# A change to a kernel

A Trainium2 kernel in raw Bass for eight cores. Each change is traced through the code before it is run; then its result is given, and at the end why.

## The inputs

From the reference program:

~~~python
kernel_name = 'mk_sandwich_d1_jaxref_1024_491c61'
def setup_inputs(seed: int = 0):
    np.random.seed(seed)
    _w = jnp.asarray
    def _L0_attn_setup():
        import jax, jax.numpy as jnp
        import numpy as np
        HEADS = 8
        K_SIZE = 64
        key = jax.random.key(seed)
        k1, k2, k3, k4 = jax.random.split(key, 4)
        B, C, D = (4, 2048, 1024)
        return {'x': jax.random.normal(k1, (B, C, D), dtype=jnp.float32), 'Mq': jax.random.normal(k2, (D, HEADS * K_SIZE), dtype=jnp.float32) * 0.02, 'Mk': jax.random.normal(k3, (D, HEADS * K_SIZE), dtype=jnp.float32) * 0.02, 'Mv': jax.random.normal(k4, (D, 1024), dtype=jnp.float32) * 0.02}
    _L0_attn_in = _L0_attn_setup()
    def _L0_ffn_setup():
        import jax, jax.numpy as jnp
        import numpy as np
        DIM = 1024
        HIDDEN = 3072
        SCALE = 1.0 / 127.0
        def _dequant(w_int, dtype):
            return w_int.astype(dtype) * jnp.asarray(SCALE, dtype)
        key = jax.random.key(seed)
        k_x, k_g, k_u, k_d = jax.random.split(key, 4)
        x = jax.random.normal(k_x, (4, 2048, DIM), dtype=jnp.float32)
        w_gate = jax.random.randint(k_g, (HIDDEN, DIM), -127, 128, dtype=jnp.int32)
        w_up = jax.random.randint(k_u, (HIDDEN, DIM), -127, 128, dtype=jnp.int32)
        w_down = jax.random.randint(k_d, (DIM, HIDDEN), -127, 128, dtype=jnp.int32)
        return {'x': x, 'w_gate': w_gate, 'w_up': w_up, 'w_down': w_down}
    _L0_ffn_in = _L0_ffn_setup()
    _d = {
        "L0_attn_x": _L0_attn_in["x"],
        "L0_attn_Mq": _L0_attn_in["Mq"],
        "L0_attn_Mk": _L0_attn_in["Mk"],
        "L0_attn_Mv": _L0_attn_in["Mv"],
        "L0_ffn_w_gate": _L0_ffn_in["w_gate"],
        "L0_ffn_w_up": _L0_ffn_in["w_up"],
        "L0_ffn_w_down": _L0_ffn_in["w_down"],
    }
    _x0 = _d["L0_attn_x"]
    _d["L0_attn_x"] = jax.random.normal(jax.random.fold_in(jax.random.key(seed), 1), (16, 2048, 1024), dtype=_x0.dtype)
    del _x0
    return _d
~~~

## The kernel

This version passes the check below. Parts that the changes do not touch are left out, as marked.

~~~python
import numpy as np
from collections import namedtuple
from contextlib import ExitStack
import concourse.bass as bass
import concourse.mybir as mybir
from concourse.bass_utils import run_bass_kernel_spmd
from concourse.alu_op_type import AluOpType
F32 = mybir.dt.float32
BF16 = mybir.dt.bfloat16
I32 = mybir.dt.int32
AF = mybir.ActivationFunctionType
AL = AluOpType
NB = 2
D = 1024
HID = 3072
NHT = 24
NBLK = 8
NKT = 256
ROW = 1088
EPS = 1e-5
EPS4 = 1e-5 * (254.0 * 127.0 * 127.0) ** 2
LEAD = 42
WD_EARLY = 10
SLOTS_PER_BLK = 32
Slot = namedtuple("Slot", "kind T blk which i g j c bank before eng count")
def slot_order():
    def tp(T):
        return ("tp", T, T // 4, None, None, None, None, None)
    def qk(blk, which, i):
        return ("qk", None, blk, which, i, None, None, None)
    def qkn(blk, which, i, g):
        return ("qkn", None, blk, which, i, g, None, None)
    def val(blk, j, c):
        return ("v", None, blk, None, None, None, j, c)
    ahead = [tp(T) for T in range(4)]
    ahead += [qk(0, w, i) for w in range(2) for i in range(4)]
    ahead += [tp(4), tp(5)]
    halves = [[qkn(1, w, i, g) for w in range(2) for i in range(4)] for g in range(2)]
    ahead += halves[0][:6] + [tp(6)] + halves[0][6:7] + [tp(7)] + halves[0][7:] + halves[1]
    n = 0
    for blk in range(2):
        for c in range(2):
            for j in range(4):
                if n in (8, 10, 12, 14):
                    ahead.append(tp(4 + n // 2))
                ahead.append(val(blk, j, c))
                n += 1
    for blk in (2, 3):
        keys = [qk(blk, w, i) for w in range(2) for i in range(4)]
        vals = [val(blk, j, c) for j in range(4) for c in range(2)]
        for u, unit in enumerate(keys + vals if blk == 2 else vals + keys):
            if u % 4 == 2:
                ahead.append(tp(4 * (blk + 1) + u // 4))
            ahead.append(unit)
    units = []
    for part in ((4, 5), (6,), (7,)):
        units += [qk(blk, w, i) for blk in part for w in range(2) for i in range(4)]
        units += [val(blk, j, c) for blk in part for j in range(4) for c in range(2)]
    turn_at = {u: 20 + i for i, u in enumerate((1, 3, 5, 6, 25, 27, 29, 30, 33, 37, 41, 45))}
    steps, at = [], 0
    turned2 = 0
    for K in range(LEAD):
        upto = 64 * (K + 1) // LEAD
        step = []
        for u in range(at, upto):
            step.append(units[u])
            if u in turn_at:
                step.append(tp(turn_at[u]))
        if turned2 < 4 and K == (30, 32, 39, 40)[turned2]:
            step.insert(1, ("tp2", turned2, None, None, None, None, None, None))
# ... lines 71 to 74 left out
def slot_table():
    ahead, steps = slot_order()
    table, last, count = [], {}, {"dve": 0, "act": 0}
    def add(what, bank, eng):
        count[eng] += 1
        table.append(Slot(*what, bank, last.get(bank), eng, count[eng]))
        last[bank] = len(table) - 1
    n = k = 0
    for what in ahead:
        if what[0] == "tp":
            add(what, 4 + k % 4, "dve")
            k += 1
# ... lines 87 to 91 left out
    for step in steps:
        first = len(table)
        turns = any(what[0] in ("tp", "tp2") for what in step)
        for k, what in enumerate(step):
            two = not turns and len(step) > 1
            eng = "dve" if what[0] in ("tp", "tp2") or two and k == 0 else "act"
            add(what, 2 + n % 2, eng)
            n += 1
        of_step.append(range(first, len(table)))
    return table, len(ahead), of_step, [last[b] for b in (0, 1)], [last[b] for b in range(4, 8)]
SLOTS, NAHEAD, STEP_SLOTS, LAST_O, LAST_S = slot_table()
NSLOT = len(SLOTS)
TP_AT = {s.T: p for p, s in enumerate(SLOTS) if s.kind == "tp"}
TP2_AT = {s.T: p for p, s in enumerate(SLOTS) if s.kind == "tp2"}
FIRST_V = {s.blk: p for p, s in reversed(list(enumerate(SLOTS))) if s.kind == "v"}
LAST_UNIT = {s.blk: p for p, s in enumerate(SLOTS) if s.kind not in ("tp", "tp2")}
DIRECT = (8, 22)
def v_loads(K, c):
    return sum(k >= DIRECT[c] for k in range(K % 6, K + 1, 6))
def qk_slots(blk, which):
    return [p for p, s in enumerate(SLOTS) if s.blk == blk and s.which == which]
def v_slots(pair, half):
    return [p for p, s in enumerate(SLOTS) if s.kind == "v" and s.blk // 2 == pair and s.j % 2 == half]
STATS_AT, NORM_AT = {}, {}
for _T in range(32):
# ... lines 117 to 121 left out
    else:
        _s, _n = TP_AT[_T] - 5, TP_AT[_T] - 2
    STATS_AT.setdefault(_s, []).append(_T)
    NORM_AT.setdefault(_n, []).append(_T)
LN_EVEN = {18: [("stat", 0, 0)], 19: [("stat", 0, 1)], 20: [("stat", 1, 0), ("var", None, 0)],
           21: [("stat", 1, 1), ("var", None, 1)], 22: [("res", None, 0)], 23: [("res", None, 1)],
           24: [("st3", None, 0)], 25: [("st3", None, 1), ("out", None, 0)], 26: [("out", None, 1)]}
LN_ODD = {18: [("stat", 0, 0), ("stat", 0, 1)],
# ... lines 130 to 132 left out
TURN_EVEN, TURN_ODD = {26: 0, 27: 1}, {23: 0, 24: 1}
SCALE_EVEN, SCALE_ODD = {21: (0,), 22: (1,)}, {20: (0, 1)}
def group_of(K):
    G = (K - 18) // 16
    return (G, K - 16 * G) if 0 <= G < 16 else (None, None)
def ln_steps(K):
    G, off = group_of(K)
    return [] if G is None else [(G, *step) for step in (LN_EVEN, LN_ODD)[G % 2].get(off, [])]
def ln_scales(K):
    G, off = group_of(K)
    return [] if G is None else [(G, d) for d in (SCALE_EVEN, SCALE_ODD)[G % 2].get(off, ())]
def turn_of(K):
    G, off = group_of(K)
    d = None if G is None else (TURN_EVEN, TURN_ODD)[G % 2].get(off)
    return None if d is None or G < 2 else 2 * G + d
def av_of(K):
    if not 4 <= K < NKT + 4:
        return []
    lo = 4 * (K // 4 - 1) + 2 * (K % 2)
    return [(lo, K % 4 // 2), (lo + 1, K % 4 // 2)]
def av_count(K, c):
    return 8 * (K // 4) + 4 * c + K % 4 + 1
def unload_of(K):
    if K < 6 or K > NKT + 4 or K % 2:
        return None
    return (K // 4 - 1, 0) if K % 4 == 2 else (K // 4 - 2, 1)
def build():
    nc = bass.Bass("TRN2", target_bir_lowering=False, dynamic_dma_scratch_size=16384)
    x_hbm = nc.dram_tensor("x", [NB, 2048, D], F32, kind="ExternalInput").ap()
    mq_hbm = nc.dram_tensor("mq", [D, 512], F32, kind="ExternalInput").ap()
    mk_hbm = nc.dram_tensor("mk", [D, 512], F32, kind="ExternalInput").ap()
    mv_hbm = nc.dram_tensor("mv", [D, D], F32, kind="ExternalInput").ap()
    gu_hbm = nc.dram_tensor("gu", [NHT, 128, 2048], I32, kind="ExternalInput").ap()
    wd_hbm = nc.dram_tensor("wd", [NHT, 128, 1024], I32, kind="ExternalInput").ap()
    out_hbm = nc.dram_tensor("out", [NB, 2048, D], F32, kind="ExternalOutput").ap()
    gu_bf = nc.dram_tensor("gu_bf", [NHT, 128, 2, ROW], BF16, kind="Internal").ap()
    qk_d = nc.dram_tensor("qk_d", [16, 128, 2048], BF16, kind="Internal").ap()
    v_d = nc.dram_tensor("v_d", [2 * NB, 2, 128, 4096], BF16, kind="Internal").ap()
    es = ExitStack()
    def sb(name, shape, dt, scope=es):
        return scope.enter_context(nc.sbuf_tensor(name, shape, dt))
    def pt(name, shape, dt):
        return es.enter_context(nc.psum_tensor(name, shape, dt))
    def sem(name):
        return es.enter_context(nc.semaphore(name))
    q_xl = [sem(f"q_xl{i}") for i in range(4)]
    q_w = [sem(f"q_w{i}") for i in range(6)]
    q_qks = [sem(f"q_qks{i}") for i in range(NBLK)]
    q_vs = [sem(f"q_vs{i}") for i in range(4)]
    q_qk = [sem(f"q_qk{i}") for i in range(2)]
    q_v = [sem(f"q_v{i}") for i in range(12)]
    q_x1 = [sem(f"q_x1{i}") for i in range(8)]
    q_conv = [sem(f"q_conv{i}") for i in range(NHT)]
    q_wgu = [sem(f"q_wgu{i}") for i in range(4)]
    q_wd = sem("q_wd")
    q_out = [sem(f"q_out{i}") for i in range(8)]
    pe_slot, pe_s, pe_av = sem("pe_slot"), sem("pe_s"), sem("pe_av")
    pe_gate, pe_up, pe_dn, pe_x2 = sem("pe_gate"), sem("pe_up"), sem("pe_dn"), sem("pe_x2")
    act_xn, act_ev, act_exp, act_tanh = sem("act_xn"), sem("act_ev"), sem("act_exp"), sem("act_tanh")
    act_sc2, act_half, act_sc4 = sem("act_sc2"), sem("act_half"), sem("act_sc4")
    dve_const, dve_chain = sem("dve_const"), sem("dve_chain")
    dve_varA, dve_varB, dve_varC = sem("dve_varA"), sem("dve_varB"), sem("dve_varC")
    dve_ev, dve_rs, dve_vs = sem("dve_ev"), sem("dve_rs"), [sem("dve_vs0"), sem("dve_vs1")]
    dve_unl, dve_res2, dve_x2, dve_x2T = sem("dve_unl"), sem("dve_res2"), sem("dve_x2"), sem("dve_x2T")
    dve_stt, dve_h, dve_half, dve_res4 = sem("dve_stt"), sem("dve_h"), sem("dve_half"), sem("dve_res4")
    pool_io, pool_rs = sem("pool_io"), sem("pool_rs")
    pool_A, pool_B, pool_C = sem("pool_A"), sem("pool_B"), sem("pool_C")
    ev_sem = {"dve": dve_ev, "act": act_ev}
    mhalf = sb("mhalf", [128, 2], F32)
    ident = sb("ident", [128, 128], BF16)
    warm = sb("warm", [128, 1], F32)
    bnB = sb("bnB", [128, 96], F32)
    mvB = sb("mvB", [128, 16], F32)
    vfB = sb("vfB", [128, 8], F32)
    rsB = sb("rsB", [128, 8], F32)
    nbB = sb("nbB", [128, 8], F32)
    bnC = sb("bnC", [128, 24], F32)
    mvC = sb("mvC", [128, 4], F32)
    vfC = sb("vfC", [128, 2], F32)
    rsC = sb("rsC", [128, 2], F32)
    nbC = sb("nbC", [128, 2], F32)
    accx = sb("accx", [128, 16], F32)
    rsx = sb("rsx", [128, 16], F32)
    E = sb("E", [128, 10 * 1024], BF16)
    vt = [sb(f"vt{i}", [128, 512], BF16) for i in range(12)]
    qk = sb("qk", [128, 2 * 3072], BF16)
    x1 = [sb(f"x1_{i}", [128, 1024], F32) for i in range(4)]
    y2 = [sb(f"y2_{i}", [128, 1024], F32) for i in range(3)]
    x2 = [sb(f"x2_{i}", [128, 1024], BF16) for i in range(2)]
    x2T = [sb("x2T0", [128, 8 * 512], BF16)]
    ramp = ExitStack()
    io_p = sb("io_p", [128, 128], F32, ramp)
    io_c = sb("io_c", [128, 128], F32, ramp)
    bnA = sb("bnA", [128, 48], F32, ramp)
    mvA = sb("mvA", [128, 8], F32, ramp)
    vfA = sb("vfA", [128, 4], F32, ramp)
    rsA = sb("rsA", [128, 4], F32, ramp)
    nbA = sb("nbA", [128, 4], F32, ramp)
    xl = [sb(f"xl{i}", [128, 1024], F32, ramp) for i in range(4)]
    xn = [sb(f"xn{i}", [128, 1024], BF16, ramp) for i in range(4)]
    wq = sb("wq", [128, 8 * 512], BF16, ramp)
    wk = sb("wk", [128, 8 * 512], BF16, ramp)
    wv = sb("wv", [128, 8 * 1024], BF16, ramp)
    xnT = [sb(f"xnT{i}", [128, 8 * 512], BF16, ramp) for i in range(2)]
    vst = [sb(f"vst{i}", [128, 4096], BF16, ramp) for i in range(4)]
    qst = [sb(f"qst{i}", [128, 2048], BF16, ramp) for i in range(2)]
    kst = [sb(f"kst{i}", [128, 2048], BF16, ramp) for i in range(2)]
    ramp.close()
    th = sb("th", [128, 512], F32)
    wgu = [sb(f"wgu{i}", [128, 2048], BF16) for i in range(4)]
    wd = sb("wd_sb", [128, NHT * 1024], BF16)
    hT = sb("hT", [128, NHT * 512], BF16)
    y4 = [sb(f"y4_{i}", [128, 1024], F32) for i in range(2)]
    x1 += [sb(f"x1_{i}", [128, 1024], F32) for i in range(4, 8)]
    x2T += [sb("x2T1", [128, 8 * 512], BF16)]
    with ExitStack() as early:
        turned = [early.enter_context(nc.psum_tensor(f"tp{i}", [128, 1024], BF16)) for i in range(8)]
    O = [pt(f"O{i}", [128, 512], F32) for i in range(2)]
    F = [pt(f"F{i}", [128, 512], F32) for i in range(2)]
    S = pt("S", [128, 2048], F32)
    BANKS = O + F
    def gate_bank(n, ht):
        return O[0] if n == NBLK - 1 and ht % 2 else F[0]
    def xnT_part(T):
        return bass.AP(xnT[T // 4 % 2], 128 * (T % 4), [[4096, 128], [512, 8], [1, 128]])
    def x2T_part(n):
        return bass.AP(x2T[n // 4 % 2], 128 * (n % 4), [[4096, 128], [512, 8], [1, 128]])
    def x_tile(T):
        return x1[T] if T < 4 else xl[T % 4]
    def v_slot(K, c):
        return 6 * c + K % 6
    def y2_half(G, c, d):
        return y2[(2 * G + c) % 3][:, 512 * d:512 * (d + 1)]
    def copied_to(s):
        if s.kind == "tp":
            return xnT_part(s.T), turned[s.bank][:, :]
        if s.kind == "tp2":
            return x2T_part(s.T), turned[s.bank][:, :]
        if s.kind == "v":
            st = vst[2 * (s.blk // 2 % 2) + s.j % 2]
            return (bass.AP(st, 2048 * s.c + 256 * (s.blk % 2) + 128 * (s.j // 2),
                            [[4096, 128], [512, 4], [1, 128]]), BANKS[s.bank][:, :])
        if s.blk == 0:
            return (bass.AP(qk, 1024 * s.which + 256 * s.i, [[6144, 128], [3072, 2], [1, 256]]),
                    BANKS[s.bank][:, :])
        st = (qst, kst)[s.which][s.blk % 2]
        if s.kind == "qkn":
            lo = 1024 * s.g + 256 * s.i
            return st[:, lo:lo + 256], BANKS[s.bank][:, 0:256]
        return bass.AP(st, 256 * s.i, [[2048, 128], [1024, 2], [1, 256]]), BANKS[s.bank][:, :]
    def wait_copied(eng, slots):
        for who in ("dve", "act"):
            n = max([SLOTS[p].count for p in slots if SLOTS[p].eng == who], default=0)
            if n:
                eng.wait_ge(ev_sem[who], n)
    def wait_staging(eng, s):
        if s.kind in ("qk", "qkn") and s.blk >= 3:
            eng.wait_ge(q_qks[s.blk - 2], 32)
        if s.kind == "v" and s.blk >= 4:
            eng.wait_ge(dve_vs[s.blk // 2 % 2], DIRECT[s.blk // 2 % 2])
            eng.wait_ge(q_vs[2 * (s.blk // 2 % 2) + s.j % 2], 16)
    def wait_ramp(eng):
        eng.wait_ge(pe_slot, NSLOT)
        for blk in (6, 7):
            eng.wait_ge(q_qks[blk], 32)
        for i in range(4):
            eng.wait_ge(q_vs[i], 32)
    def ffn_of(s):
        return s // SLOTS_PER_BLK, s % SLOTS_PER_BLK
    with nc.Block("main") as block:
        @block.tensor
        def _(t):
            t.wait_ge(dve_const, 3)
            def slot_ready(p):
                s = SLOTS[p]
                if s.before is not None:
                    wait_copied(t, [s.before])
                if s.kind == "tp":
                    t.wait_ge(act_xn, s.T + 1)
                elif s.kind == "tp2":
                    t.wait_ge(dve_x2, s.T + 1)
                elif s.kind == "qkn":
                    wait_copied(t, [TP_AT[4 * s.blk + 2 * s.g + j] for j in range(2)])
                elif s.kind == "qk":
                    wait_copied(t, [TP_AT[4 * s.blk + j] for j in range(4)])
                else:
                    wait_copied(t, [TP_AT[4 * s.blk + s.j]])
                    t.wait_ge(q_w[4 + s.c], 16)
            def turn(bank, tile):
                for dt in range(8):
                    mm = t.transpose(bank[:, 128 * dt:128 * (dt + 1)], tile[:, 128 * dt:128 * (dt + 1)],
                                     ident[:, :])
                return mm
            def turn_x2(n, u, m):
                t.wait_ge(dve_x2, n + 1)
                if u <= NHT:
                    t.wait_ge(dve_h, NHT * (m // 8) + u)
                elif u % 2 == 0:
                    t.wait_ge(dve_half, m // 2)
                else:
                    t.wait_ge(act_half, m // 2 + 1)
                turn(turned[2 if u > NHT and u % 2 else 3], x2[n % 2]).then_inc(pe_x2, 1)
            def slot(p):
                s = SLOTS[p]
                slot_ready(p)
                if s.kind == "tp2":
                    return turn(turned[s.bank], x2[s.T % 2]).then_inc(pe_slot, 1)
                if s.kind == "tp":
                    return turn(turned[s.bank], xn[s.T % 4]).then_inc(pe_slot, 1)
                bank = BANKS[s.bank]
                for dt in range(8):
                    if s.kind == "v":
                        lo = 512 * dt + 128 * s.j
                        mm = t.matmul(bank[:, :], xnT[s.blk % 2][:, lo:lo + 128],
                                      wv[:, 1024 * dt + 512 * s.c:1024 * dt + 512 * (s.c + 1)],
                                      start=dt == 0, stop=dt == 7)
                    else:
                        w, lo = (wq, wk)[s.which], 512 * dt + 128 * s.i
                        at, n = (512 * dt, 512) if s.kind == "qk" else (512 * dt + 256 * s.g, 256)
                        mm = t.matmul(bank[:, 0:n], w[:, lo:lo + 128], xnT[s.blk % 2][:, at:at + n],
                                      start=dt == 0, stop=dt == 7)
                mm.then_inc(pe_slot, 1)
            def block0(which, rows, half):
                w, p = (wq, wk)[which], 4 + 4 * which
                at, n = (0, 512) if half is None else (256 * half, 256)
                for dt in rows:
                    if dt % 4 == 0:
                        t.wait_ge(q_w[2 * which + dt // 4], 16)
                    for i in range(4):
                        if dt == 0:
                            wait_copied(t, [s for s in (SLOTS[p + i].before,) if s is not None])
                        mm = t.matmul(BANKS[SLOTS[p + i].bank][:, at:at + n],
                                      w[:, 512 * dt + 128 * i:512 * dt + 128 * (i + 1)],
                                      xnT[0][:, 512 * dt + at:512 * dt + at + n],
                                      start=dt == 0 and not half, stop=dt == 7 and half != 0)
                        if dt == 7 and half != 0:
                            mm.then_inc(pe_slot, 1)
            def warm_up(n):
                for _ in range(n):
                    t.matmul(S[:, 1536:2048], ident[:, :], vt[0][:, :], start=True, stop=True)
# ... lines 373 to 426 left out
            def up(n, ht):
                i = NHT * n + ht
                if ht:
                    t.wait_ge(dve_h, i)
                elif n:
                    t.wait_ge(dve_half, 4 * n)
                for dt in range(8):
                    mm = t.matmul(F[1][:, :], wgu[i % 4][:, 1024 + 128 * dt:1024 + 128 * (dt + 1)],
                                  x2T[n % 2][:, 512 * dt:512 * (dt + 1)], start=dt == 0, stop=dt == 7)
                mm.then_inc(pe_up, 1)
# ... lines 437 to 458 left out
            slot(1)
            wait_copied(t, [TP_AT[0], TP_AT[1]])
            block0(0, range(4), 0)
            slot(2)
            slot(3)
            block0(0, range(4, 8), 0)
            wait_copied(t, [TP_AT[2], TP_AT[3]])
            block0(0, range(8), 1)
            block0(1, range(8), None)
            for p in range(12, NAHEAD):
                slot(p)
            for K in range(LEAD):
                av = av_of(K)
                for k, p in enumerate(STEP_SLOTS[K]):
                    slot(p)
                    if p + 1 in STEP_SLOTS[K] and SLOTS[p + 1].kind in ("qk", "v") and av:
                        values(*av.pop(0))
                for K_, c in av:
                    values(K_, c)
                scores(K)
            for s in range(SLOTS_PER_BLK * NBLK):
                K = s + LEAD
                n, u = ffn_of(s)
                av = av_of(K)
                if turn_of(K - 1) and u > NHT:
                    t.wait_ge(dve_x2T, turn_of(K - 1) - 3)
                if turn_of(K):
                    turn_x2(turn_of(K), u, 8 * n + max(u - NHT, 0))
                if u < NHT:
                    gate(n, u)
                else:
                    down(n, (u - NHT) // 2, u % 2, 0)
                if av:
                    values(*av[0])
                if u < NHT and turn_of(K):
                    t.wait_ge(dve_x2T, turn_of(K) - 3)
                if u < NHT:
                    up(n, u)
                else:
                    down(n, (u - NHT) // 2, u % 2, 1)
                if av:
                    values(*av[1])
                if K < NKT:
                    scores(K)
        @block.scalar
        def _(a):
            a.wait_ge(dve_const, 1)
            a.activation(warm[:, :], mhalf[:, 0:1], AF.Identity, bias=mhalf[:, 1:2], scale=mhalf[:, 0:1])
            def normalize(T):
                if T >= 4:
                    a.wait_ge(pe_slot, TP_AT[T - 4] + 1)
                a.wait_ge(pool_A, T + 1)
                a.activation(xn[T % 4][:, :], x_tile(T)[:, :], AF.Identity, bias=nbA[:, T % 4:T % 4 + 1],
                             scale=rsA[:, T % 4:T % 4 + 1]).then_inc(act_xn, 1)
            def load_x(T):
                a.dma_start(xl[T % 4][:, :],
                            x_hbm[T // 16, 128 * (T % 16):128 * (T % 16 + 1), :]).then_inc(q_xl[T % 4], 16)
            def copy_slot(p):
                for T in NORM_AT.get(p, []):
                    normalize(T)
                    if 12 <= T + 4 < 32:
                        a.wait_ge(act_xn, T + 1)
                        load_x(T + 4)
                s = SLOTS[p]
                if s.eng == "act":
                    dst, src = copied_to(s)
                    wait_staging(a, s)
                    a.wait_ge(pe_slot, p + 1)
                    a.copy(dst, src).then_inc(act_ev, 1)
            def exponential(K):
                if not 0 <= K < NKT:
                    return
                to = bass.AP(E, 1024 * (K % 4), [[10240, 128], [1024 * (4 + K % 6 - K % 4), 2], [1, 1024]])
                a.wait_ge(pe_s, K + 1)
                a.activation(to, S[:, :], AF.Exp, scale=0.125,
                             accum_out=accx[:, K % 16:K % 16 + 1]).then_inc(act_exp, 1)
            def scale2(G, d):
                s = 2 * (G % 2) + d
                a.wait_ge(pool_B, 4 * G + d + 1)
                for c in range(2):
                    part = y2_half(G, c, d)
                    a.activation(part, part, AF.Identity, bias=nbB[:, s:s + 1],
                                 scale=rsB[:, s:s + 1]).then_inc(act_sc2, 1)
            def scale4(m):
                s = m % 2
                a.wait_ge(pool_C, m + 1)
                a.activation(y4[s][:, :], y4[s][:, :], AF.Identity, bias=nbC[:, s:s + 1],
                             scale=rsC[:, s:s + 1]).then_inc(act_sc4, 1)
            for p in range(NAHEAD):
                copy_slot(p)
            for K in range(LEAD):
                exponential(K - 1)
                for G, d in ln_scales(K):
                    scale2(G, d)
                for p in STEP_SLOTS[K]:
                    copy_slot(p)
            for s in range(SLOTS_PER_BLK * NBLK):
                K = s + LEAD
                n, u = ffn_of(s)
                exponential(K - 1)
                if u < NHT:
                    i = NHT * n + u
                    if i:
                        a.wait_ge(dve_h, i)
                    else:
                        a.wait_ge(act_xn, 32)
                    a.wait_ge(pe_gate, i + 1)
                    a.activation(th[:, :], gate_bank(n, u)[:, :], AF.Tanh,
                                 scale=1.0 / 254.0).then_inc(act_tanh, 1)
                for G, d in ln_scales(K):
                    scale2(G, d)
                if u == 1 and n:
                    scale4(4 * n - 1)
                if u > NHT + 1 and u % 2:
                    scale4(4 * n + (u - NHT) // 2 - 1)
                if u >= NHT and u % 2 == 0:
                    m = 4 * n + (u - NHT) // 2
                    if m < 4 * NBLK - 1:
                        if m >= 2:
                            a.wait_ge(dve_res4, m - 1)
                        a.wait_ge(pe_dn, 2 * m + 1)
                        a.copy(y4[m % 2][:, 0:512], F[0][:, :]).then_inc(act_half, 1)
            m = 4 * NBLK - 1
            a.wait_ge(pool_C, m + 1)
            a.wait_ge(dve_res4, m - 1)
            a.activation(y4[m % 2][:, 0:512], F[0][:, :], AF.Identity, bias=nbC[:, m % 2:m % 2 + 1],
                         scale=rsC[:, m % 2:m % 2 + 1]).then_inc(act_sc4, 1)
        @block.vector
        def _(v):
            chain = [0]
            def statistics(left, right, bn, mv, vf, s, eps, out):
                for half, part in ((0, left), (1, right)):
                    if part is not None:
                        o = 12 * s + 6 * half
                        v.bn_stats(bn[:, o:o + 6], part).then_inc(dve_chain, 1)
                        chain[0] += 1
                v.wait_ge(dve_chain, chain[0])
                v.bn_aggr(mv[:, 2 * s:2 * s + 2], bn[:, 12 * s:12 * s + 12]).then_inc(dve_chain, 1)
                chain[0] += 1
                v.wait_ge(dve_chain, chain[0])
                v.tensor_scalar(vf[:, s:s + 1], mv[:, 2 * s + 1:2 * s + 2], eps, None,
                                AL.add).then_inc(out, 1)
            def statistics1(T):
                if T < 4:
                    v.wait_ge(q_x1[T], 16)
                else:
                    v.wait_ge(q_xl[T % 4], 16 * (T // 4))
                x_ = x_tile(T)
                statistics(x_[:, 0:512], x_[:, 512:1024], bnA, mvA, vfA, T % 4, EPS, dve_varA)
            def copy_slot(p):
                for T in STATS_AT.get(p, []):
                    statistics1(T)
                s = SLOTS[p]
                if s.eng == "dve":
                    dst, src = copied_to(s)
                    wait_staging(v, s)
                    v.wait_ge(pe_slot, p + 1)
                    v.tensor_copy(dst, src).then_inc(dve_ev, 1)
            def unload(Q, c):
                G, u = Q // 4, 2 * (Q // 4) + c
                v.wait_ge(pe_av, av_count(4 * Q + 3, c))
                for d in range(2):
                    part = y2_half(G, c, d)
                    if Q % 4 == 0:
                        if u >= 3:
                            v.wait_ge(dve_res2, 4 * ((u - 3) // 2) + 2 * d + (u - 3) % 2 + 1)
                        v.tensor_copy(part, O[d][:, :]).then_inc(dve_unl, 1)
                    else:
                        v.wait_ge(dve_unl, 2 * (2 * (Q - 1) + c) + d + 1)
                        v.tensor_tensor(part, part, O[d][:, :], AL.add).then_inc(dve_unl, 1)
            def scale_values(K, c):
                if not 0 <= K < NKT:
# ... lines 631 to 636 left out
                if K < DIRECT[c]:
                    st, lo = vst[2 * c + K % 2], 512 * (K % 16 // 2)
                    wait_copied(v, v_slots(c, K % 2))
                    if K >= 6:
                        v.wait_ge(pe_av, av_count(K - 6, c))
                    v.tensor_scalar(v_[:, :], st[:, lo:lo + 512], r, None, AL.mult).then_inc(dve_vs[c], 1)
                else:
                    v.wait_ge(q_v[v_slot(K, c)], 16 * v_loads(K, c))
                    v.tensor_scalar(v_[:, :], v_[:, :], r, None, AL.mult).then_inc(dve_vs[c], 1)
            def layernorm2(G, what, c, d):
                n, s = 2 * G + d, 2 * (G % 2) + d
                xt = x1[n % 8]
                if what == "stat":
                    o = 12 * s + 6 * c
                    v.wait_ge(dve_unl, 2 * (2 * (4 * G + 3) + c) + d + 1)
                    v.bn_stats(bnB[:, o:o + 6], y2_half(G, c, d)).then_inc(dve_chain, 1)
                    chain[0] += 1
                elif what == "var":
                    statistics(None, None, bnB, mvB, vfB, s, EPS, dve_varB)
                elif what == "res":
                    v.wait_ge(q_x1[n % 8], 16 * (n // 8 + 1))
                    v.wait_ge(act_sc2, 4 * G + 2 * d + 2)
                    for c_ in range(2):
                        part = xt[:, 512 * c_:512 * (c_ + 1)]
                        v.tensor_tensor(part, part, y2_half(G, c_, d), AL.add).then_inc(dve_res2, 1)
                elif what == "st3":
                    v.wait_ge(dve_res2, 4 * G + 2 * d + 2)
                    statistics(xt[:, 0:512], xt[:, 512:1024], bnB, mvB, vfB, 4 + s, EPS, dve_varB)
                else:
                    v.wait_ge(pool_B, 4 * G + 2 + d + 1)
                    if 2 <= n < 6:
                        v.wait_ge(pe_slot, TP2_AT[n - 2] + 1)
                    elif n >= 6:
                        v.wait_ge(pe_x2, n - 5)
                    v.tensor_scalar(x2[d][:, :], xt[:, :], mvB[:, 2 * (4 + s):2 * (4 + s) + 1],
                                    rsB[:, 4 + s:5 + s], AL.subtract, AL.mult).then_inc(dve_x2, 1)
            def copy_x2T(n, bank):
                if n == 4:
                    wait_ramp(v)
                v.wait_ge(pe_x2, n - 3)
                v.tensor_copy(x2T_part(n), turned[bank][:, :]).then_inc(dve_x2T, 1)
            def residual4(m):
                v.wait_ge(act_sc4, m + 1)
                v.tensor_tensor(x1[m % 8][:, :], x1[m % 8][:, :], y4[m % 2][:, :],
                                AL.add).then_inc(dve_res4, 1)
            def right_statistics(m):
                v.wait_ge(dve_half, m + 1)
                s = m % 2
                v.bn_stats(bnC[:, 12 * s + 6:12 * s + 12], y4[s][:, 512:1024]).then_inc(dve_chain, 1)
                chain[0] += 1
                statistics(None, None, bnC, mvC, vfC, s, EPS4, dve_varC)
            def left_statistics(m, src):
                o = 12 * (m % 2)
                v.bn_stats(bnC[:, o:o + 6], src).then_inc(dve_chain, 1)
                chain[0] += 1
            v.memset(mhalf[:, :], -0.5).then_inc(dve_const, 1)
            v.wait_ge(pool_io, 2)
            v.tensor_tensor(ident[:, :], io_p[:, :], io_c[:, :], AL.is_equal).then_inc(dve_const, 1)
            v.memset(vt[0][:, :], 1.0).then_inc(dve_const, 1)
            for p in range(NAHEAD):
# ... lines 697 to 706 left out
            for s in range(SLOTS_PER_BLK * NBLK):
                K = s + LEAD
# ... lines 709 to 725 left out
                if u < NHT:
                    i = NHT * n + u
                    v.wait_ge(act_tanh, i + 1)
                    v.scalar_tensor_tensor(th[:, :], th[:, :], 1.0, gate_bank(n, u)[:, :],
                                           AL.add, AL.mult).then_inc(dve_stt, 1)
                    if i == 0:
                        v.wait_ge(pe_slot, NSLOT)
                    v.wait_ge(dve_stt, i + 1)
                    v.wait_ge(pe_up, i + 1)
                    v.tensor_tensor(hT[:, 512 * u:512 * (u + 1)], th[:, :], F[1][:, :],
                                    AL.mult).then_inc(dve_h, 1)
                elif half == 0:
                    if j:
                        right_statistics(m - 1)
                elif m < 4 * NBLK - 1:
                    v.wait_ge(act_half, m + 1)
                    left_statistics(m, y4[m % 2][:, 0:512])
                    v.wait_ge(pe_dn, 2 * m + 2)
                    v.tensor_copy(y4[m % 2][:, 512:1024], F[1][:, :]).then_inc(dve_half, 1)
            m = 4 * NBLK - 1
            s = m % 2
            residual4(m - 1)
            v.wait_ge(pe_dn, 2 * m + 1)
            left_statistics(m, F[0][:, :])
            v.wait_ge(pe_dn, 2 * m + 2)
            v.bn_stats(bnC[:, 12 * s + 6:12 * s + 12], F[1][:, :]).then_inc(dve_chain, 1)
            chain[0] += 1
            statistics(None, None, bnC, mvC, vfC, s, EPS4, dve_varC)
            v.wait_ge(pool_C, m + 1)
            v.wait_ge(dve_res4, m - 1)
            v.tensor_scalar(y4[s][:, 512:1024], F[1][:, :], mvC[:, 2 * s:2 * s + 1], rsC[:, s:s + 1],
                            AL.subtract, AL.mult).then_inc(dve_half, 1)
            v.wait_ge(dve_half, m + 1)
            v.tensor_tensor(x1[m % 8][:, 512:1024], x1[m % 8][:, 512:1024], y4[s][:, 512:1024],
                            AL.add).then_inc(dve_res4, 1)
            v.wait_ge(act_sc4, m + 1)
            v.tensor_tensor(x1[m % 8][:, 0:512], x1[m % 8][:, 0:512], y4[s][:, 0:512],
                            AL.add).then_inc(dve_res4, 1)
        @block.gpsimd
        def _(g):
            roots = [0]
            def root(rs, vf, s):
                g.tensor_tensor(rs[:, s:s + 1], vf[:, s:s + 1], mhalf[:, 0:1], AL.pow).then_inc(pool_rs, 1)
                roots[0] += 1
            def shift(nb, mv, rs, s, out):
                g.wait_ge(pool_rs, roots[0])
                g.tensor_scalar(nb[:, s:s + 1], mv[:, 2 * s:2 * s + 1], rs[:, s:s + 1], -1.0,
                                AL.mult, AL.mult).then_inc(out, 1)
            def layernorm1(T):
                g.wait_ge(dve_varA, T + 1)
                root(rsA, vfA, T % 4)
                shift(nbA, mvA, rsA, T % 4, pool_A)
            def layernorm2(G, what, d):
                s = 2 * (G % 2) + d
                if what == "var":
                    g.wait_ge(dve_varB, 4 * G + d + 1)
                    root(rsB, vfB, s)
                    shift(nbB, mvB, rsB, s, pool_B)
                else:
                    g.wait_ge(dve_varB, 4 * G + 2 + d + 1)
                    g.tensor_tensor(rsB[:, 4 + s:5 + s], vfB[:, 4 + s:5 + s], mhalf[:, 0:1],
                                    AL.pow).then_inc(pool_B, 1)
            def layernorm4(m):
                g.wait_ge(dve_varC, m + 1)
                root(rsC, vfC, m % 2)
                shift(nbC, mvC, rsC, m % 2, pool_C)
            def load_w(q, w, src, cols, rows, part):
                lo, n = rows
                at, width = part
                g.dma_start(
                    bass.AP(w, lo * cols + at, [[8 * cols, 128], [cols, n], [1, width]]),
                    bass.AP(src.tensor, 128 * lo * cols + at, [[cols, 128], [128 * cols, n], [1, width]]),
                ).then_inc(q_w[q], 16)
            def convert(c):
                g.dma_start(
                    bass.AP(gu_bf.tensor, c * 256 * ROW, [[2 * ROW, 128], [ROW, 2], [1, 1024]]),
                    bass.AP(gu_hbm.tensor, c * 262144, [[2048, 128], [1024, 2], [1, 1024]]),
                ).then_inc(q_conv[c], 16)
            def load_wd(c):
                g.dma_start(wd[:, 1024 * c:1024 * (c + 1)], wd_hbm[c, :, :]).then_inc(q_wd, 16)
            def after_slot(p):
                for T in STATS_AT.get(p, []):
                    if T >= 4:
                        layernorm1(T)
                c = converted_at.get(p)
                if c is not None:
                    g.wait_ge(pe_slot, p)
                    convert(c)
            ahead_units = [p for p in range(NAHEAD) if SLOTS[p].kind != "tp"]
            beside_units = [p for p in range(NAHEAD, NSLOT) if SLOTS[p].kind != "tp"]
            converted_at = {ahead_units[24 + 4 * c]: c for c in range(12)}
            converted_at.update({beside_units[2 + 4 * c]: 12 + c for c in range(12)})
            g.iota(io_p[:, :], pattern=[[0, 128]], base=0, channel_multiplier=1,
                   allow_small_or_imprecise_dtypes=True).then_inc(pool_io, 1)
            g.iota(io_c[:, :], pattern=[[1, 128]], base=0, channel_multiplier=0,
                   allow_small_or_imprecise_dtypes=True).then_inc(pool_io, 1)
            g.wait_ge(dve_const, 1)
            g.wait_ge(q_x1[0], 16)
            load_w(0, wq, mq_hbm, 512, (0, 4), (0, 512))
# ... lines 825 to 838 left out
            for K in range(LEAD):
# ... lines 840 to 844 left out
                if K >= LEAD - WD_EARLY // 2:
                    g.wait_ge(pe_slot, max(TP_AT[31], qk_slots(7, 1)[-1]) + 1)
                    for c in range(2):
                        load_wd(2 * (K - LEAD) + WD_EARLY + c)
            for s in range(SLOTS_PER_BLK * NBLK):
                K = s + LEAD
# ... lines 851 to 865 left out
        def _(sp):
            def load_x(T):
                if T < 4:
                    dst, q = x1[T], q_x1[T]
                else:
                    dst, q = xl[T % 4], q_xl[T % 4]
                    if T >= 8:
                        sp.wait_ge(act_xn, T - 3)
                sp.dma_start(dst[:, :], x_hbm[T // 16, 128 * (T % 16):128 * (T % 16 + 1), :]).then_inc(q, 16)
            def store_qk(blk, which):
                st = (qst, kst)[which][blk % 2]
                wait_copied(sp, qk_slots(blk, which))
                sp.dma_start(
                    bass.AP(qk_d.tensor, 2 * blk * 128 * 2048 + 1024 * which,
                            [[2048, 128], [128 * 2048, 2], [1, 1024]]),
                    bass.AP(st, 0, [[2048, 128], [1024, 2], [1, 1024]])).then_inc(q_qks[blk], 16)
            def store_v(pair, half):
                i = 2 * (pair % 2) + half
                wait_copied(sp, v_slots(pair, half))
                sp.dma_start(v_d[pair, half, :, :], vst[i][:, :]).then_inc(q_vs[i], 16)
            def load_qk(G):
                base = 3072 * (G % 2)
                if G >= 2:
                    sp.wait_ge(q_qks[G // 2], 32)
                    sp.wait_ge(pe_s, 16 * (G - 1))
                    sp.dma_start(qk[:, base:base + 2048], qk_d[G, :, :]).then_inc(q_qk[G % 2], 16)
                for lo in (0, 64):
                    k = (qk_d[G, 64 - lo:128 - lo, 1024:2048] if G >= 2 else
                         qk[64 - lo:128 - lo, base + 1024:base + 2048])
                    sp.dma_start(qk[lo:lo + 64, base + 2048:base + 3072], k).then_inc(q_qk[G % 2], 16)
            def load_v(K, c):
                if not DIRECT[c] <= K < NKT:
                    return
                b, tile, i = K // 128, K % 16, v_slot(K, c)
                sp.wait_ge(q_vs[2 * c + tile % 2], 16 * (b + 1))
                if K >= 6:
                    sp.wait_ge(pe_av, av_count(K - 6, c))
                lo = 512 * (tile // 2)
                sp.dma_start(vt[i][:, :], v_d[2 * b + c, tile % 2, :, lo:lo + 512]).then_inc(q_v[i], 16)
            def load_x1(n):
                if n >= 8:
                    sp.wait_ge(q_out[n % 8], 16 * (n // 8))
                sp.dma_start(x1[n % 8][:, :],
                             x_hbm[n // 16, 128 * (n % 16):128 * (n % 16 + 1), :]).then_inc(q_x1[n % 8], 16)
            def load_wgu(i):
                ht = i % NHT
                if i < NHT:
                    sp.wait_ge(q_conv[ht], 16)
                if i >= 4:
                    sp.wait_ge(pe_up, i - 3)
                sp.dma_start(bass.AP(wgu[i % 4], 0, [[2048, 128], [1024, 2], [1, 1024]]),
                             gu_bf[ht, :, :, 0:1024]).then_inc(q_wgu[i % 4], 16)
            def store_out(m):
                sp.wait_ge(dve_res4, m + 1)
                sp.dma_start(out_hbm[m // 16, 128 * (m % 16):128 * (m % 16 + 1), :],
                             x1[m % 8][:, :]).then_inc(q_out[m % 8], 16)
            for T in range(4):
                load_x(T)
            sp.wait_ge(q_w[1], 16)
            load_x(4)
            load_x(5)
            sp.wait_ge(q_w[2], 16)
            load_x(6)
            load_x(7)
            sp.wait_ge(q_w[5], 16)
            for T in range(8, 12):
                load_x(T)
            wait_copied(sp, qk_slots(0, 1))
            load_qk(0)
            load_qk(1)
            store_qk(1, 0)
            store_qk(1, 1)
            store_v(0, 0)
            store_v(0, 1)
            for blk in (2, 3):
                store_qk(blk, 0)
                store_qk(blk, 1)
            for K in range(LEAD):
                if K % 16 == 0 and K >= 16:
                    load_qk(K // 16 + 1)
                for p in STEP_SLOTS[K]:
                    s = SLOTS[p]
                    if s.kind == "qk" and s.i == 3:
                        store_qk(s.blk, s.which)
                    if p == FIRST_V[4]:
                        store_v(1, 0)
                        store_v(1, 1)
                    if p == LAST_UNIT[5]:
                        store_v(2, 0)
                        store_v(2, 1)
                    if p == LAST_UNIT[7]:
                        store_v(3, 0)
                        store_v(3, 1)
                for K_, c in av_of(K):
                    load_v(K_ + 6, c)
                if K >= LEAD - 4:
                    i = K - (LEAD - 4)
                    if i == 0:
                        sp.wait_ge(act_xn, 32)
                        sp.wait_ge(pe_slot, TP_AT[31] + 1)
                    load_wgu(i)
            for s in range(SLOTS_PER_BLK * NBLK):
                K = s + LEAD
                n, u = ffn_of(s)
                if K % 16 == 0 and K // 16 + 1 < 16:
                    load_qk(K // 16 + 1)
                if K % 16 == 12 and 44 <= K < NKT:
                    if K == 44:
                        wait_ramp(sp)
                    load_x1(2 * (K // 16))
                    load_x1(2 * (K // 16) + 1)
                av = av_of(K)
                if av:
                    load_v(av[0][0] + 6, av[0][1])
                if u < NHT and NHT * n + u + 4 < NHT * NBLK:
                    load_wgu(NHT * n + u + 4)
                if av:
                    load_v(av[1][0] + 6, av[1][1])
                if u in (0, 2) and n:
                    store_out(4 * n - (2 if u == 0 else 1))
                if u >= NHT + 4 and u % 2 == 0:
                    store_out(4 * n + (u - NHT) // 2 - 2)
            m = 4 * NBLK - 1
            store_out(m - 1)
            for lo in (512, 0):
                sp.wait_ge(dve_res4, m + (1 if lo else 2))
                sp.dma_start(out_hbm[m // 16, 128 * (m % 16):128 * (m % 16 + 1), lo:lo + 512],
                             x1[m % 8][:, lo:lo + 512]).then_inc(q_out[m % 8], 16)
            for i in range(8):
                sp.wait_ge(q_out[i], 16 * (4 + (i == m % 8)))
    es.close()
    return nc
_CACHE = {}
def kernel(L0_attn_x, L0_attn_Mq, L0_attn_Mk, L0_attn_Mv,
           L0_ffn_w_gate, L0_ffn_w_up, L0_ffn_w_down):
    x = np.ascontiguousarray(np.asarray(L0_attn_x, dtype=np.float32))
    mq = np.ascontiguousarray(np.asarray(L0_attn_Mq, dtype=np.float32))
    mk = np.ascontiguousarray(np.asarray(L0_attn_Mk, dtype=np.float32))
    mv = np.ascontiguousarray(np.asarray(L0_attn_Mv, dtype=np.float32))
    wg = np.asarray(L0_ffn_w_gate, dtype=np.int32).reshape(NHT, 128, 8, 128)
    wu = np.asarray(L0_ffn_w_up, dtype=np.int32).reshape(NHT, 128, 8, 128)
    gu = np.ascontiguousarray(np.stack([wg, wu], axis=1).transpose(0, 4, 1, 3, 2)).reshape(NHT, 128, 2048)
    wd = np.asarray(L0_ffn_w_down, dtype=np.int32).reshape(D, NHT, 128)
    wd = np.ascontiguousarray(wd.transpose(1, 2, 0))
    if "nc" not in _CACHE:
        _CACHE["nc"] = build()
# ... lines 1012 to 1021 left out
~~~

## The check

Each version is built for the chip and then run in the instruction-level simulator with its race detector on. The run must end, and the outputs must be finite and agree with the reference within bounds. A version can fail by a data race, a semaphore race, a deadlock, NaN or inf, wrong values, a read of memory that it has not written, or a refusal by the build. The simulator fills memory that was never written with NaN and refuses most reads of bytes that still belong to an earlier tile.

## Change 1, to the kernel above

~~~diff
--- before.py
+++ after.py
@@ -20,6 +20,7 @@
 EPS = 1e-5
 EPS4 = 1e-5 * (254.0 * 127.0 * 127.0) ** 2
 LEAD = 42
+POOL_XN = 20
 WD_EARLY = 10
 SLOTS_PER_BLK = 32
 Slot = namedtuple("Slot", "kind T blk which i g j c bank before eng count")
@@ -196,6 +197,7 @@
     dve_unl, dve_res2, dve_x2, dve_x2T = sem("dve_unl"), sem("dve_res2"), sem("dve_x2"), sem("dve_x2T")
     dve_stt, dve_h, dve_half, dve_res4 = sem("dve_stt"), sem("dve_h"), sem("dve_half"), sem("dve_res4")
     pool_io, pool_rs = sem("pool_io"), sem("pool_rs")
+    pool_xn = sem("pool_xn")
     pool_A, pool_B, pool_C = sem("pool_A"), sem("pool_B"), sem("pool_C")
     ev_sem = {"dve": dve_ev, "act": act_ev}
     mhalf = sb("mhalf", [128, 2], F32)
@@ -308,7 +310,10 @@
                 if s.before is not None:
                     wait_copied(t, [s.before])
                 if s.kind == "tp":
-                    t.wait_ge(act_xn, s.T + 1)
+                    if s.T < POOL_XN:
+                        t.wait_ge(act_xn, s.T + 1)
+                    else:
+                        t.wait_ge(pool_xn, s.T - POOL_XN + 1)
                 elif s.kind == "tp2":
                     t.wait_ge(dve_x2, s.T + 1)
                 elif s.kind == "qkn":
@@ -515,10 +520,16 @@
                             x_hbm[T // 16, 128 * (T % 16):128 * (T % 16 + 1), :]).then_inc(q_xl[T % 4], 16)
             def copy_slot(p):
                 for T in NORM_AT.get(p, []):
+                    if T >= POOL_XN:
+                        continue
                     normalize(T)
                     if 12 <= T + 4 < 32:
                         a.wait_ge(act_xn, T + 1)
                         load_x(T + 4)
+                s = SLOTS[p - 1]
+                if s.kind == "tp" and POOL_XN <= s.T < 28:
+                    a.wait_ge(pool_xn, s.T - POOL_XN + 1)
+                    load_x(s.T + 4)
                 s = SLOTS[p]
                 if s.eng == "act":
                     dst, src = copied_to(s)
@@ -561,7 +572,8 @@
                     if i:
                         a.wait_ge(dve_h, i)
                     else:
-                        a.wait_ge(act_xn, 32)
+                        a.wait_ge(act_xn, POOL_XN)
+                        a.wait_ge(pool_xn, 32 - POOL_XN)
                     a.wait_ge(pe_gate, i + 1)
                     a.activation(th[:, :], gate_bank(n, u)[:, :], AF.Tanh,
                                  scale=1.0 / 254.0).then_inc(act_tanh, 1)
@@ -772,9 +784,16 @@
                 g.tensor_scalar(nb[:, s:s + 1], mv[:, 2 * s:2 * s + 1], rs[:, s:s + 1], -1.0,
                                 AL.mult, AL.mult).then_inc(out, 1)
             def layernorm1(T):
+                s = T % 4
                 g.wait_ge(dve_varA, T + 1)
-                root(rsA, vfA, T % 4)
-                shift(nbA, mvA, rsA, T % 4, pool_A)
+                root(rsA, vfA, s)
+                if T < POOL_XN:
+                    shift(nbA, mvA, rsA, s, pool_A)
+                else:
+                    g.wait_ge(pe_slot, TP_AT[T - 4] + 1)
+                    g.wait_ge(pool_rs, roots[0])
+                    g.tensor_scalar(xn[s][:, :], xl[s][:, :], mvA[:, 2 * s:2 * s + 1], rsA[:, s:s + 1],
+                                    AL.subtract, AL.mult).then_inc(pool_xn, 1)
             def layernorm2(G, what, d):
                 s = 2 * (G % 2) + d
                 if what == "var":
@@ -961,7 +980,8 @@
                 if K >= LEAD - 4:
                     i = K - (LEAD - 4)
                     if i == 0:
-                        sp.wait_ge(act_xn, 32)
+                        sp.wait_ge(act_xn, POOL_XN)
+                        sp.wait_ge(pool_xn, 32 - POOL_XN)
                         sp.wait_ge(pe_slot, TP_AT[31] + 1)
                     load_wgu(i)
             for s in range(SLOTS_PER_BLK * NBLK):
~~~

### Trace

1. Hunks in order.
 - `POOL_XN = 20`, a new constant.
 - `pool_xn`, a new semaphore.
 - PE `slot_ready`: a "tp" slot with T >= 20 waits `pool_xn >= T-19` in place of `act_xn >= T+1`.
 - ACT `copy_slot`: `normalize` and its following `load_x(T+4)` are skipped for T >= 20. One slot after each tp with T 20..27, ACT waits `pool_xn` and loads T+4 into `xl[T % 4]`.
 - ACT first tanh: `act_xn >= 32` becomes `act_xn >= 20` and `pool_xn >= 12`.
 - Pool `layernorm1`: for T >= 20 it skips `nbA`/`pool_A`, waits `pe_slot` and `pool_rs`, and writes `xn[s]` from `xl[s]`, `mvA`, `rsA`.
 - SP: the wait before the first early `load_wgu` is split in the same way.

2. Semaphore totals. `normalize` runs for T = 0..19, so `act_xn` ends at 20 and `pool_A` reaches 20. The largest remaining ACT wait is `pool_A >= 20`, at T=19. `pool_xn` rises once for each T = 20..31, ending at 12. PE asks for 1 at T=20, 9 at T=28 and 12 at T=31. The other printed `act_xn` waits are SP's `T - 3` for T = 8..11 and ACT's `T + 1` with T <= 19. No printed wait still asks for `act_xn` 32. Several ranges of the queues' loops are left out and are not guessed at.

3. Is every x tile still loaded exactly once? SP loads 0..11. ACT's old branch has `12 <= T + 4 < 32` with T <= 19, hence 12..23. The new branch, `POOL_XN <= s.T < 28`, gives 24..31. `copy_slot` runs for every p, so every tp with T 20..27 is some `SLOTS[p - 1]`. At p=0 the expression reads `SLOTS[-1]`, the last slot. Only a tp with T 20..27 there could act, and those sit at units 1..30 of 64. Nothing is loaded twice.

4. Slot positions relative to NAHEAD. `turn_at` places tps after units 1, 3, 5, 6, 25, 27, 29, 30, 33, 37, 41, 45. Counting the tps between them, tp20..23 sit at 2, 5, 8, 10; tp24..27 at 30, 33, 36, 38; tp28..30 at 42, 47, 52. tp31 is at 58, because K=30 has units 45 and 46 and a tp2 is inserted at index 1 before it. By the visible `TP_AT[_T] - 5`, statistics for 20..23 fall at -3, 0, 3, 5; for 24..27 at 25, 28, 31, 33; for 28..31 at 37, 42, 47, 53. Lines 117 to 121 are left out and may treat some T differently.

5. Does a later load starve the statistics? Load 24 is issued at ACT slot 3 and its statistics come at 25. Load 28 is issued at 31 for statistics at 37; load 31 at 39 for 53. Each load precedes its consumer in slot order. DVE's `v.wait_ge(q_xl[T % 4], 16 * (T // 4))` therefore has an issuer that is not waiting for those statistics.

6. Can the three-way wait close a cycle? Take T=24. ACT at 31 waits `pool_xn >= 5`. Pool issues that work at 25, after `dve_varA >= 25` and `pe_slot >= TP_AT[20] + 1`, which is relative slot 2. DVE at 25 needs load 24, issued by ACT at 3. PE at 30 waits for Pool, whose preceding converts wait `pe_slot >= p` for p no later than 25. All dependencies point to earlier slots. At T=23, Pool at 5 waits for tp19: block 3 inserts it before its fifteenth unit, placing it at -3. T=31 at 53 waits for tp27 at 38. The order runs forward there too.

7. Pool also serves layer norm 2, which blocks its queue. T=28 statistics are at unit 30, in K=20 (units 30, 31). The G=0 variance at K=20 needs `unload(3, 1)`, hence `pe_av` 32, reached by PE values through K=19. PE reaches tp28 only in K=22 (units 33, 34). At K=24, Pool's "st3" needs DVE's residual at K=22, which needs `scale2` at ACT's K=21. ACT's final new wait in `copy_slot`, for T=27, is at relative slot 39 in K=20, before that. Pool's T=27 work is at relative slot 33, earlier again. The exact interleaving on lines 840 to 844 is left out, but no printed dependency goes backwards by steps.

8. `xn[s]` reuse. Pool waits `pe_slot, TP_AT[T - 4] + 1`, so PE has read the old tile before the write. For T=20..23 the old writer was ACT, and PE's transpose of that tile waited for ACT. PE then reads the new tile after `pool_xn`, attached to the producing instruction. All eight cores must finish before it completes, as the Trainium skill's GPSIMD reference states.

9. `xl[s]` is read by Pool with no `q_xl` wait of its own. DVE waited on `q_xl` before `bn_stats`, then `dve_chain`, then incremented `dve_varA`, which Pool waits for: the load is ordered transitively. The next load into that buffer is behind `pool_xn` of the same T, and DVE's reads came before that. `q_xl` also cannot gain the next 16 before DVE's earlier wait.

10. `mvA` and `rsA`. Could statistics for T=24 overwrite `mvA` column 0 while Pool still reads T=20? DVE waits for load 24, which ACT issued after `pool_xn >= 1`, incremented by that very reader. Across the handover, T=20 overwrites what `normalize(16)` read; load 20 follows `a.wait_ge(act_xn, T + 1)` with T=16. `rsA` is rewritten only after `dve_varA` in the same chain. The new `rsA` is read after `g.wait_ge(pool_rs, roots[0])`, where `root` has just counted itself.

11. Ramp aliases. `th` takes 2048 bytes over `io_p`, `io_c`, the A statistics (through byte 1312) and the start of `xl0`. The first tanh waits `act_xn` 20 and `pool_xn` 12, covering readers on both engines, and through Pool the DVE writes. `wgu` spans bytes 2048 to 18432, over `xl` and part of `xn0`; SP waits both counts and tp31. `load_wd` reaches `xn`, but Pool waits for tp31, which consumed the last `xn`. PE's order makes the earlier transposes complete as well.

12. Operand legality and values. Pool works on SBUF only: f32 in, bf16 out, two [128,1] f32 pointers. Subtract then multiply gives (x - mean) * rstd, the same function as scale with bias -mean*rstd. `vfA` already includes EPS. Partitions match, so each Q7 core reads its own 16. Sharing SBUF interfaces with DVE affects time only.

13. Weighing. The riskiest new access is Pool's long read of `xl`/`mvA` against the next load and statistics. It is closed by ACT's `a.wait_ge(pool_xn, s.T - POOL_XN + 1)` before `load_x(s.T + 4)`. No fault was found in the printed lines; the residual doubt lies in unseen waits and the hidden Pool order. The forecast is a pass.

Verdict before the run: it passes the check (chance of passing: 90 in 100).

### Result

The version passed the check. It also gave the right result on a Trainium2 chip.

## Why change 1 passed

A near version deadlocked:

~~~text
DeadlockException: Deadlock detected!
simulate(): machine quiescent with 5 timeline(s) still parked — deadlock:
  Core 0: SP is stuck at I-21373 (EventSemaphore, just before kernel.py:934): act_xn (Sem188) is 20 and must be >= 32. Everything found on this core that adds to it has run; ACT I-14007 (Activation, kernel.py:516) is the last in program order.
  Core 0: ACT is stuck at I-14310 (EventSemaphore, just before kernel.py:577): act_xn (Sem188) is 20 and must be >= 32. Everything found on this core that adds to it has run; ACT I-14007 (Activation, kernel.py:516) is the last in program order.
[cut]
~~~

From that version to this one:

~~~diff
--- before.py
+++ after.py
@@ -573,5 +573,6 @@
                         a.wait_ge(dve_h, i)
                     else:
-                        a.wait_ge(act_xn, 32)
+                        a.wait_ge(act_xn, POOL_XN)
+                        a.wait_ge(pool_xn, 32 - POOL_XN)
                     a.wait_ge(pe_gate, i + 1)
                     a.activation(th[:, :], gate_bank(n, u)[:, :], AF.Tanh,
@@ -980,5 +981,6 @@
                     i = K - (LEAD - 4)
                     if i == 0:
-                        sp.wait_ge(act_xn, 32)
+                        sp.wait_ge(act_xn, POOL_XN)
+                        sp.wait_ge(pool_xn, 32 - POOL_XN)
                         sp.wait_ge(pe_slot, TP_AT[31] + 1)
                     load_wgu(i)
~~~

The change moves the normalization of tiles 20 to 31 from ACT to Pool, so `act_xn` stops at 20 and `pool_xn` carries the other 12. It could most easily have broken at the waits that meant "all 32 tiles are normalized": before the first tanh, which reuses the ramp memory through `th`, and before SP's first `load_wgu`.

The rule comes from the code: a wait needs a count that increments can reach. Both places now wait `act_xn, POOL_XN` and `pool_xn, 32 - POOL_XN`, that is 20 and 12, and `layernorm1` supplies exactly 12 increments.

The near version kept `act_xn, 32` in both. Its message reports SP at I-21373 and ACT at I-14310 with `act_xn` 20 and needing 32, and ACT I-14007 as the last increment in program order. The differing lines are those two waits.

Pool's read of `xl`, `mvA` and `rsA` is kept safe by ACT's `a.wait_ge(pool_xn, s.T - POOL_XN + 1)` before `load_x(s.T + 4)` for T 20 to 27 (no x load follows T 28 to 31), and its write of `xn` by `g.wait_ge(pe_slot, TP_AT[T - 4] + 1)`. Removing either was not run. The version also gave the right result on the chip.

The trace in hindsight. The forecast was right. Step 2 decided it, with step 11: totals 20 and 12, with every printed wait within them. Step 13 ranked Pool's read of `xl` as riskiest; the near version shows the two end-of-ramp waits failing, which those steps had covered.

Step 11 is false in one figure, "through byte 1312". Its conclusion stands, as `th` still reaches into `xl0`.

Step 4 rested on left-out lines 117 to 121 and step 7 on 840 to 844. The pass settles the doubts about unseen `act_xn` waits and Pool's order for this version.

To carry over. When part of a counted job moves to another engine with its own semaphore, recount each wait on the old total, including those that guard reuse of memory, and split it between the two counts.
